# A change to a kernel

A Trainium2 kernel in raw Bass. Each change is traced through the code before it is run; then its result is given, and at the end why.

## The inputs

From the reference program:

~~~python
kernel_name = 'mk_vit_tower_d1_tok_img512_r4_ed41d7'
~~~

The reference program's inputs, by name, type and shape:

~~~text
x: float32 [64, 2, 104, 104]
L0_tok_gamma: float32 [10, 104, 104]
L0_tok_beta: float32 [10, 104, 104]
L0_tok_W: float32 [128, 10, 8, 8]
L0_tok_b: float32 [128]
L0_attn_Wqkv: float32 [1536, 128]
L0_attn_Wout: float32 [128, 512]
L0_attn_bout: float32 [128]
L0_attn_proj: float32 [64, 64]
L0_ffn_Wg: float32 [128, 8]
L0_ffn_W: float32 [8, 128, 512]
L0_ffn_V: float32 [8, 128, 512]
L0_ffn_W2: float32 [8, 512, 128]
~~~

## The kernel

This version passes the check below. Parts that the changes do not touch are left out, as marked.

~~~python
from contextlib import ExitStack
import numpy as np
# ... lines 3 to 8 stand in the diff
ACT = mybir.ActivationFunctionType
AX_X = mybir.AxisListType.X
B, C, S = 64, 2, 104
PATCH, HALF = 8, 4
NP1 = S // PATCH
NP2 = NP1 + 1
TOK = NP1 * NP1
D = 128
HEADS, DH, NF = 8, 64, 64
F, E = 512, 8
NTOK = B * TOK
GI = 8
NG = B // GI
R0, R1 = GI * NP1, GI * NP2
PW = S + 2 * HALF
NPAIR = B // 2
PT = 2 * TOK
CH = 85
# ... lines 27 to 29 left out
TT = 256
NT = (2 * NTOK) // TT + E
RW = D + 2
QS = DH ** -0.5
# ... lines 34 to 40 left out
def constants():
    c = np.zeros((128, NCONST), np.float32)
    def seg(k):
        return c[:, SEG[k][0]:SEG[k][1]]
# ... lines 45 to 48 left out
    seg("sel0")[:R1, :R0] = (p[:R1, None] // NP2 == np.arange(R0)[None] // NP1) / NSTAT
    edge = ((p % NP2 == 0) | (p % NP2 == NP2 - 1)).astype(np.float32)
    seg("wab")[:, 0] = 5 - 2 * edge
# ... lines 52 to 57 stand in the diff
    for ch in (0, 2):
        seg("dup")[CH - 1, 2 * ch:2 * ch + 2] = 100
    seg("tri")[:] = p[:, None] < p[None]
    seg("ones")[:] = 1
    for ch in range(4):
# ... lines 63 to 71 left out
def at_least(eng, sem, value):
    if not (isinstance(value, int) and value <= 0):
        eng.wait_ge(sem, value)
# ... lines 75 to 79 left out
def build(nc, x, gamma, beta, convw, convb, wqkv, wout, bout, proj, wg, ffw, ffv, ffw2, const, out):
    with ExitStack() as ctx:
        cst = ctx.enter_context(nc.sbuf_tensor("cst", [128, NCONST], F32))
        counts = ctx.enter_context(nc.sbuf_tensor("counts", [128, E], F32))
        sorted_rows = nc.dram_tensor("sorted_rows", [E * CAP + TT, RW], F32, kind="Internal").ap()
        bank = [ctx.enter_context(nc.psum_tensor(f"bank{i}", [128, 512], F32)) for i in range(8)]
        tokens(nc, x, gamma, beta, convw, convb, wqkv, wout, bout, proj, wg, const, out, cst, counts, sorted_rows, bank)
        experts(nc, ffw, ffv, ffw2, out, cst, counts, sorted_rows, bank)
def tokens(nc, x, gamma, beta, convw, convb, wqkv, wout, bout, proj, wg, const, out, cst, counts, sorted_rows, bank):
    with ExitStack() as ctx:
        def sb(name, shape, dt=F32):
            return ctx.enter_context(nc.sbuf_tensor(name, shape, dt))
        def sem(name):
            return ctx.enter_context(nc.semaphore(name))
# ... lines 94 to 100 stand in the diff
        nrm0 = sb("nrm0", [R0, NP1, D])
        nrm44 = sb("nrm44", [R1, NP2, D])
        colsum = sb("colsum", [R1, 4])
        part = sb("part", [R1, 4])
        imgstat = sb("imgstat", [R1, 2, 2])
        imgtmp = sb("imgtmp", [R1, 2])
        imgvar = sb("imgvar", [R1, 2])
        imgrstd = sb("imgrstd", [R1, 2])
# ... lines 109 to 130 stand in the diff
        mv = sb("mv", [CH, 2, 4, 2])
        rstd = sb("rstd", [CH, 2, 4])
        vare = sb("vare", [CH, 2, 4])
        logit = sb("logit", [CH, 4, E])
# ... lines 135 to 141 left out
        both = sb("both", [CH, 4, E])
        before = sb("before", [CH, 5, E])
        slots = sb("slots", [CH, 4, E])
        pslot = sb("pslot", [CH, 2, 4, E])
# ... lines 146 to 152 stand in the diff
        def s(name):
            if name not in S_:
                S_[name] = sem(name)
            return S_[name]
# ... lines 157 to 161 left out
        pj_raw = big[0:NF, o + 1152:o + 1280].rearrange("p (t d) -> p t d", t=2)
        pjT = big[:, o + 1280:o + 1408]
        woT = big[:, o + 1408:o + 2432].rearrange("p (j h n) -> p j h n", j=4, h=2)
# ... lines 165 to 170 stand in the diff
                for k in range(4):
                    step(4 * g + k, k, g, par, True, not (first and k < 1), not (first and k < 2),
# ... lines 173 to 177 left out
            group(NG - 1, fr=False, par=1)
            for k in range(3):
                step(NPAIR + k, k, NG, 0, False, k < 1, k < 2, True, False)
        def pairs(n):
# ... lines 182 to 190 stand in the diff
        @block.sync
        def _(sp):
            sp.dma_start(cst[:], const).then_inc(s("small_in"), 16)
            sp.dma_start(wc_raw, convw.rearrange("e (g c) y x -> e g (c y x)", g=5)).then_inc(s("small_in"), 16)
            sp.dma_start(qkv_raw[:], wqkv.rearrange("(t j e) d -> e t j d", t=3, e=128)).then_inc(s("small_in"), 16)
            sp.dma_start(wo_raw, wout.rearrange("o (j e) -> o j e", j=4)).then_inc(s("small_in"), 16)
            for t in range(2):
                sp.dma_start(pj_raw[:, t], proj).then_inc(s("small_in"), 16)
            sp.dma_start(wg_sb[:], wg).then_inc(s("small_in"), 16)
            sp.dma_start(bout_sb[:], bout.rearrange("(d a) -> d a", a=1)).then_inc(s("small_in"), 16)
# ... lines 201 to 207 stand in the diff
                    img = x[bass.ds(GI * g + b, 1)].rearrange("b c y x -> (b c) y x")
                    sp.dma_start(raw0[NP1 * b:NP1 * (b + 1)], img.rearrange("c (y k) x -> y c k x", k=PATCH)
# ... lines 210 to 219 left out
            sp.wait_ge(s("pads_zero"), 1)
            load_group(0)
            sp.wait_ge(s("small_in"), 16 * NSMALL)
            pad = K("padrow").rearrange("p (a n) -> p a n", a=2)
            sp.dma_start(out[NTOK:NTOK + TT].rearrange("(a p) n -> p a n", a=2), pad[:, :, 0:D]).then_inc(s("pads_out"), 16)
            sp.dma_start(sorted_rows[E * CAP:E * CAP + TT].rearrange("(a p) n -> p a n", a=2), pad).then_inc(s("pads_out"), 16)
# ... lines 226 to 240 left out
        def _(pe):
# ... lines 242 to 246 left out
            def end(mm):
                mm.then_inc(s("setup_mm"), 1)
            pe.wait_ge(s("small_in"), 16 * NSMALL)
            o_ = begin()
# ... lines 251 to 253 left out
            o_ = begin()
            pe.transpose(o_[:, 0:128], wc_raw[:, 4], ident)
            end(pe.transpose(o_[:, 128:192], pj_raw.rearrange("p t d -> p (t d)"), ident[0:NF, 0:NF]))
            o_ = begin()
# ... lines 258 to 261 left out
            for t in range(2):
                o_ = begin()
# ... lines 264 to 268 left out
            for jj in range(2):
                o_ = begin()
# ... lines 271 to 274 left out
            for q in range(10):
                o_ = begin()
# ... lines 277 to 281 left out
            o_ = begin()
            for g in range(5):
                mm_ = pe.matmul(o_[:, 0:TOK], wct[:, g], bT[:, g].rearrange("p y x -> p (y x)"), start=(g == 0), stop=(g == 4))
            end(mm_)
# ... lines 286 to 293 stand in the diff
                pe.wait_ge(s("norm_done"), 2 * (G + 1))
                at_least(pe, s("front_evac"), NPIECE * G + f)
                src, rows = ((nrm0, R0), (nrm44, R1))[kind]
                for i in range(w):
                    px = px0 + i
                    t = pe.transpose(bank[0][:, rows * i:rows * i + rows], src[:, px], ident[0:rows, 0:rows])
                t.then_inc(s("front_t"), 1)
            image_stats(0)
            for f in range(NPIECE):
                front_piece(0, f)
# ... lines 304 to 309 stand in the diff
                    for q in range(5):
                        t = pe.matmul(bank[1][:, 0:PT], wct[:, q],
# ... lines 312 to 335 stand in the diff
                    for ch in range(4):
# ... lines 337 to 390 stand in the diff
                    for i in range(2):
                        for j in range(4):
                            t = pe.matmul(bank[7][:, TOK * i:TOK * i + TOK], mm[:, pc, i, j, 0:D],
                                          qf[:, pc, j, TOK * i:TOK * i + TOK], start=(j == 0), stop=(j == 3))
                    t.then_inc(s("out_done"), 1)
                if b:
                    if a:
                        pe.wait_ge(s("h1_ready"), n + 1)
                    pe.wait_ge(s("k_exp"), 4 * mb + 4)
                    context(pb, 1, bank[1])
                    pe.wait_ge(s("g_copied"), 2 * mb + 1)
                    context_out(0, 0)
                if c:
                    pe.wait_ge(s("attn_added"), mc + 1)
                    if a:
                        pe.wait_ge(s("ln1_x"), n + 1)
                    for ch in range(4):
                        lo = (ch // 2) * TOK + (ch % 2) * (CH - 1)
                        t = pe.transpose(bank[2][0:CH, D * ch:D * ch + D], h1T[:, (k + 2) % 4, lo:lo + CH], ident)
                    t.then_inc(s("h2t_done"), 1)
# ... lines 411 to 429 stand in the diff
                    t = pe.matmul(o_[:, :], xtok[0:r, p, 2 * i + h], kf[0:r, 2 * i + h], start=(h == 0), stop=(h == 1))
                t.then_inc(s("g_done"), 1)
            def context_out(i, jj):
                o_ = bank[(6, 1)[jj]]
# ... lines 434 to 437 left out
                t.then_inc(s("m_done"), 1)
            steps(pe, step)
        @block.vector
        def _(ve):
            ve.memset(raw44[:], 0.0).then_inc(s("pads_zero"), 1)
# ... lines 443 to 450 stand in the diff
            ve.tensor_copy(wvo[:, :, D:], K("e127").rearrange("p (h g) -> p h g", h=HEADS)).then_inc(s("wvo_ready"), 1)
            item = [0]
# ... lines 453 to 456 left out
            def end(t):
                t.then_inc(s("setup_copied"), 1)
            o_ = begin()
            end(ve.tensor_copy(wct[:, 0:4].rearrange("p g k -> p (g k)"), o_[:, :]))
            o_ = begin()
# ... lines 462 to 465 left out
            o_ = begin()
            for h in range(2):
# ... lines 468 to 481 stand in the diff
                               raw[:, C * g:C * g + C].rearrange("p c k (x i) -> p (c k) x i", i=PATCH)
                               ).then_inc(s("affine_patched"), 1)
            patch_affine(0)
            patch_affine(1)
            for g in range(5):
                o_ = begin()
                end(ve.tensor_copy(gam[:, g], o_[:, 0:TOK].rearrange("p (x y) -> p x y", x=NP1)))
                patch_affine(g + 2)
            for g in range(5):
                o_ = begin()
# ... lines 492 to 494 left out
            o_ = begin()
            end(ve.tensor_scalar(cbeta[:], o_[:, 0:TOK], convb_sb[:, 0:1], None, ALU.add))
            ve.wait_ge(s("setup_copied"), item[0])
            def image_parts(G):
                ve.wait_ge(s("colsum_ready"), 4 * (G + 1))
                sums = colsum[:].rearrange("p (s e) -> p e s", e=2)
                ve.tensor_scalar(part[:, 2:4], sums[:, 0], K("wab")[0:R1, 0:1], None, ALU.mult).then_inc(s("part_a"), 1)
                ve.wait_ge(s("part_a"), G + 1)
                at_least(ve, s("imgstat_done"), G)
                ve.scalar_tensor_tensor(out=part[:, 0:2], in0=sums[:, 1], scalar=K("wab")[0:R1, 1:2], in1=part[:, 2:4],
# ... lines 505 to 511 stand in the diff
                ve.tensor_tensor(imgvar[:], imgstat[:, :, 1], imgtmp[:], ALU.subtract).then_inc(s("imgvar_ready"), 1)
            def image_norm(G):
                ve.wait_ge(s("imgrstd_ready"), G + 1)
# ... lines 515 to 521 left out
            def front_piece(G, f, par):
                kind, px0, w = PIECES[f]
                ve.wait_ge(s("front_t"), NPIECE * G + f + 1)
                n_ = NP1 if kind == 0 else NP2
                src = bank[0][:, 0:GI * n_ * w].rearrange("p (x b y) -> p x b y", x=w, b=GI)
                for q, dy, dx in ([(0, 0, 0)] if kind == 0 else [(1, 1, 0), (2, 1, 1), (3, 0, 0), (4, 0, 1)]):
                    lo, hi = max(px0 - dx, 0), min(px0 + w - dx, NP1)
                    if lo >= hi:
                        continue
                    i0 = lo + dx - px0
                    dst = patches[:, par, q].rearrange("p b (y x) -> p x b y", y=NP1)
                    t = ve.tensor_tensor(dst[:, lo:hi], src[:, i0:i0 + hi - lo, :, dy:dy + NP1],
                                         gam[:, q, lo:hi].unsqueeze(2).to_broadcast([128, hi - lo, GI, NP1]), ALU.mult)
                t.then_inc(s("front_evac"), 1)
# ... lines 536 to 544 left out
            for f in range(NPIECE):
                front_piece(0, f, 0)
            def step(n, k, g, par, a, b, c, d, fr):
# ... lines 548 to 611 stand in the diff
                    for ch in range(4):
# ... lines 613 to 629 stand in the diff
                ve.wait_ge(s("topi_ready"), m + 1)
                ve.tensor_tensor(topf[:], topi[:, :, 0:2], K("dup")[0:CH].rearrange("p (c j) -> p c j", c=4), ALU.add
                                 ).then_inc(s("topf_ready"), 1)
                ve.wait_ge(s("topf_ready"), m + 1)
                for j in range(2):
                    t = ve.tensor_tensor(pick[:, j], K("iota8")[0:CH].unsqueeze(1).to_broadcast([CH, 4, E]),
                                         topf[:, :, j:j + 1].to_broadcast([CH, 4, E]), ALU.is_equal)
                t.then_inc(s("pick_ready"), 1)
                ve.wait_ge(s("pick_ready"), m + 1)
                ve.tensor_tensor(both[:], pick[:, 0], pick[:, 1], ALU.add).then_inc(s("both_ready"), 1)
                ve.wait_ge(s("both_ready"), m + 1)
                for ch in range(4):
                    ve.tensor_tensor(before[:, ch + 1], before[:, ch], both[:, ch], ALU.add).then_inc(s("before_step"), 1)
                    if ch < 3:
                        ve.wait_ge(s("before_step"), 4 * m + ch + 1)
                ve.wait_ge(s("before_step"), 4 * m + 4)
            def place(m, p, scattered):
                ve.wait_ge(s("egap_ready"), m + 1)
                ve.tensor_scalar(esum[:], egap[:], 1.0, None, ALU.add).then_inc(s("esum_ready"), 1)
                ve.wait_ge(s("esum_ready"), m + 1)
                ve.reciprocal(xrow[:, p, 0, :, D], esum[:]).then_inc(s("w0_ready"), 1)
# ... lines 651 to 661 stand in the diff
                ve.tensor_reduce(slotf[:], pslot[:], AX_X, ALU.add).then_inc(s("slotf_ready"), 1)
                ve.wait_ge(s("slotf_ready"), m + 1)
# ... lines 664 to 667 left out
        def _(ac):
            edges = sb("edges", [R1, C * PATCH, 2, HALF])
            edge_out = sb("edge_out", [R1, C * PATCH, 2, HALF])
            def image_sums(G):
                at_least(ac, s("front_t"), NPIECE * G)
                at_least(ac, s("norm_done"), 2 * G)
                at_least(ac, s("part_ready"), G)
                ac.wait_ge(s("raw_in"), 16 * NRAW * (G + 1))
# ... lines 676 to 726 stand in the diff
            def root(dst, src, tmp, eps, half, start, v_done, r_done, turn):
                po.tensor_scalar(tmp, src, eps, 1.0, ALU.add, ALU.mult).then_inc(v_done, 1)
                po.wait_ge(v_done, turn + 1)
                po.tensor_tensor(dst, tmp, half, ALU.pow).then_inc(r_done, 1)
            def image_root(G):
                wait_alone(po, setup_met, (s("imgvar_ready"), G + 1), (s("norm_done"), 2 * G))
                root(imgrstd[:], imgvar[:], imgeps[:], 1e-7, K("mhalf")[0:R1, 0:2], 0, s("imgeps_ready"), s("imgrstd_ready"), G)
# ... lines 734 to 736 left out
            def step(n, k, g, par, a, b, c, d, fr):
                mb, mc, md = n - 1, n - 2, n - 3
                pb, pc, pd = (k + 1) % 2, k % 2, (k + 1) % 2
# ... lines 740 to 747 stand in the diff
                    for ch in range(4):
# ... lines 749 to 752 left out
                if c:
                    wait_alone(po, setup_met, (s("ln2_mv"), 4 * (mc + 1)), (s("ln2_x"), mc))
                    root(rstd[:, 1], mv[:, 1, :, 1], vare[:, 1], 1e-5, K("mhalf")[0:CH], 0, s("ln2_vare"), s("ln2_rstd"), mc)
                    wait_alone(po, setup_met, (s("ln2_x"), mc + 1), (s("tok_next"), mc))
                    po.tensor_copy(xrow[:, pc, 1, :, 0:D], xrow[:, pc, 0, :, 0:D]).then_inc(s("row_ready"), 1)
                    for j in range(2):
# ... lines 759 to 764 stand in the diff
def experts(nc, ffw, ffv, ffw2, out, cst, counts, sorted_rows, bank):
    with ExitStack() as ctx:
        def sb(name, shape, dt=F32):
            return ctx.enter_context(nc.sbuf_tensor(name, shape, dt))
        def K(k):
            return cst[:, SEG[k][0]:SEG[k][1]]
# ... lines 771 to 788 left out
        xT = sb("xT_e", [128, 2, TT])
# ... lines 790 to 795 left out
        def s(name):
            if name not in S_:
                S_[name] = ctx.enter_context(nc.semaphore(name))
            return S_[name]
# ... lines 800 to 940 left out
        def _(po):
# ... lines 942 to 947 left out
            def add(t, p):
# ... lines 949 to 978 left out
~~~

## The check

Each version is built for the chip and then run in the instruction-level simulator with its race detector on. The run must end, and the outputs must be finite and agree with the reference within bounds. A version can fail by a data race, a semaphore race, a deadlock, NaN or inf, wrong values, a read of memory that it has not written, or a refusal by the build. The simulator fills memory that was never written with NaN and refuses most reads of bytes that still belong to an earlier tile. The race detector takes semaphore waits and drains, with what follows from them, as order. Queue order serves between TensorE's matmuls and transposes, except in the row-tile case below; on another engine it does not order a compute instruction's write after an earlier compute instruction's read, whatever the distance. It also counts as data races, when nothing orders them, two engines on one PSUM bank and 32-partition quadrant, reads included; two matmuls from different row tiles of one tiling mode into one bank and quadrant; and two Pool instructions in which different Q7 cores both read or both write the same 16 partitions, the cores being counted from each operand's start partition. A wait on an engine's compute instruction covers its earlier compute instructions. Most reads of SBUF or PSUM bytes last written under another tensor's name are refused, padding included.

## Change 1, to the kernel above

~~~diff
--- before.py
+++ after.py
@@ -3,6 +3,7 @@
 import concourse.bass as bass
 from concourse import mybir
 F32 = mybir.dt.float32
+F32R = mybir.dt.float32r
 U32 = mybir.dt.uint32
 I32 = mybir.dt.int32
 ALU = mybir.AluOpType
@@ -52,6 +53,7 @@
     seg("wab")[:, 1] = edge - 2
     for h in range(HEADS):
         seg("selr")[h, h * NF:(h + 1) * NF] = 1
+        seg("selr")[32 + h, h * NF:(h + 1) * NF] = 1
         seg("e127")[D - 1, h * HEADS + h] = 1
     seg("iota8")[:] = np.arange(8)
     seg("iotacap")[:] = np.arange(8) * CAP
@@ -94,7 +96,6 @@
         def K(k):
             return cst[:, SEG[k][0]:SEG[k][1]]
         ident, ones, tri = K("ident"), K("ones"), K("tri")
-        selr = K("selr").rearrange("p (j f) -> p j f", j=4)
         patches = sb("patches", [128, 2, 5, GI, TOK])
         raw0 = sb("raw0", [R0, C, PATCH, S])
         raw44 = sb("raw44", [R1, C, PATCH, PW])
@@ -109,22 +110,30 @@
         gam = sb("gam", [128, 5, NP1, NP1])
         cbeta = sb("cbeta", [128, TOK])
         wct = sb("wct", [128, 5, D])
-        wqp = sb("wqp", [128, HEADS * NF])
-        wkp = sb("wkp", [128, HEADS * NF])
+        wqp = sb("wqp", [128, 2, HEADS * NF], F32R)
+        wkp = sb("wkp", [128, 2, HEADS * NF], F32R)
+        pick_head = sb("pick_head", [40, 4, 128], F32R)
         wvo = sb("wvo", [128, HEADS, D + HEADS])
         wg_sb = sb("wg_sb", [128, E])
         bout_sb = sb("bout_sb", [128, 1])
         convb_sb = sb("convb_sb", [128, 1])
         h1T = sb("h1T", [128, 4, PT])
         xtok = sb("xtok", [CH, 2, 4, D])
-        xT = sb("xT", [128, 2, PT])
-        qf = sb("qf", [128, 2, 4, PT])
-        kf = sb("kf", [CH, 4, HEADS * NF])
-        gT = sb("gT", [128, 2, HEADS * NF])
-        mm = sb("mm", [128, 2, 2, 4, D + HEADS])
+        xT = sb("xT", [128, 2, 2, 384], F32R)
+        attn = sb("attn", [128, 8 * PT + 6 * HEADS * NF + 16 * (D + HEADS) + 8 * D])
+        taken = [0]
+        def piece(width, rows=128):
+            taken[0] += width
+            return attn[0:rows, taken[0] - width:taken[0]]
+        qf = piece(8 * PT).rearrange("p (s j t) -> p s j t", s=2, j=4)
+        kf = piece(4 * HEADS * NF, CH).rearrange("p (c n) -> p c n", c=4)
+        gT = piece(2 * HEADS * NF).rearrange("p (i n) -> p i n", i=2)
+        mm = piece(16 * (D + HEADS)).rearrange("p (s i j n) -> p s i j n", s=2, i=2, j=4)
+        h2 = piece(8 * D, CH).rearrange("p (s c n) -> p s c n", s=2, c=4)
+        braw = attn[0:NP1, 0:5 * C * PATCH * S].rearrange("p (c k x) -> p c k x", c=5 * C, k=PATCH)
         dsum = sb("dsum", [HEADS, PT])
         rden = sb("rden", [HEADS, PT])
-        h2 = sb("h2", [CH, 2, 4, D])
+        rparts = sb("rparts", [40, PT], F32R)
         xrow = sb("xrow", [CH, 2, 2, 4, RW])
         x2T = sb("x2T", [128, PT])
         bns = sb("bns", [CH, 2, 4, 6])
@@ -146,7 +155,7 @@
         slotf = sb("slotf", [CH, 2, 4])
         sloti = sb("sloti", [CH, 2, 2, 4], U32)
         tokid = sb("tokid", [CH, 4])
-        braw = sb("braw", [NP1, 5 * C, PATCH, S])
+        zeros = sb("zeros", [128, 384])
         big = patches[:].rearrange("p s g b t -> p (s g b t)")
         graw = big[0:NP1, 0:5 * C * PATCH * S].rearrange("p (c k x) -> p c k x", c=5 * C, k=PATCH)
         S_ = {}
@@ -165,6 +174,9 @@
         bT = big[:, o + 2432:o + 3277].rearrange("p (g y x) -> p g y x", g=5, y=NP1)
         wv_c = big[:, o + 3277:o + 3789].rearrange("p (j d) -> p j d", j=4)
         qkv_raw = sb("qkv_raw", [128, 3, 4, D])
+        logits = bank[7][:, 344:344 + 4 * E]
+        ranks = bank[7][:, 376:376 + 5 * E]
+        image_sum = bank[7][0:R1, 416:420]
         block = ctx.enter_context(nc.Block())
         def steps(eng, step):
             def group(g, first=False, fr=True, par=0):
@@ -182,9 +194,7 @@
             return min(n, NPAIR) if isinstance(n, int) else n
         PIECES = [(0, 0, 4), (0, 4, 4), (0, 8, 4), (0, 12, 1), (1, 0, 4), (1, 4, 4), (1, 8, 4), (1, 12, 2)]
         NPIECE = len(PIECES)
-        TURN = {0: [], 1: [0, 1, 2], 2: [3, 4, 5], 3: [6, 7]}
-        def pieces_by(g, k, fr):
-            return NPIECE * (g + 1) + (TURN[k][-1] + 1 if TURN[k] else 0) if fr else NPIECE * NG
+        TURN = {0: [], 1: [], 2: [0, 1, 2, 3], 3: [4, 5, 6, 7]}
         NRAW = 3 * GI + 4
         NSMALL = 10
         setup_met = (s("small_in"), 16 * NSMALL)
@@ -201,7 +211,7 @@
             sp.dma_start(convb_sb[:], convb.rearrange("(d a) -> d a", a=1)).then_inc(s("small_in"), 16)
             sp.dma_start(tokid[:], const[0:CH, SEG["tok"][0]:SEG["tok"][1]]).then_inc(s("small_in"), 16)
             sp.dma_start(graw, gamma.rearrange("c (y k) x -> y c k x", k=PATCH)).then_inc(s("gamma_in"), 16)
-            sp.dma_start(braw[:], beta.rearrange("c (y k) x -> y c k x", k=PATCH)).then_inc(s("beta_in"), 16)
+            sp.dma_start(braw, beta.rearrange("c (y k) x -> y c k x", k=PATCH)).then_inc(s("beta_in"), 16)
             def load_group(g):
                 at_least(sp, s("norm_done"), 2 * g)
                 for b in range(GI):
@@ -286,8 +296,8 @@
             pe.wait_ge(s("setup_copied"), item[0])
             def image_stats(G):
                 pe.wait_ge(s("part_ready"), G + 1)
-                pe.matmul(bank[0][0:R1, 504:506], K("sel44")[0:R1], part[:, 0:2], start=True, stop=True)
-                pe.matmul(bank[0][0:R1, 506:508], K("sel0")[0:R1], part[:, 0:2], start=True, stop=True
+                pe.matmul(image_sum[:, 0:2], K("sel44")[0:R1], part[:, 0:2], start=True, stop=True)
+                pe.matmul(image_sum[:, 2:4], K("sel0")[0:R1], part[:, 0:2], start=True, stop=True
                           ).then_inc(s("imgstat_done"), 1)
             def front_piece(G, f):
                 kind, px0, w = PIECES[f]
@@ -304,6 +314,33 @@
             def step(n, k, g, par, a, b, c, d, fr):
                 mb, mc, md = n - 1, n - 2, n - 3
                 pb, pc, pd = (k + 1) % 2, k % 2, (k + 1) % 2
+                def front(i):
+                    if fr and len(TURN[k]) > i:
+                        front_piece(g + 1, TURN[k][i])
+                def broadcast(j):
+                    pe.matmul(bank[(7, 1)[j % 2]][:, 0:PT], pick_head[:, j], rparts[:], start=True, stop=True
+                              ).then_inc(s("bc_done"), 1)
+                def k_tokens(j):
+                    lo = (j // 2) * TOK + (j % 2) * (CH - 1)
+                    products(bank[4 + j % 2][:, :], lambda a_: xT[:, pb, a_, lo:lo + 128], lambda a_: wkp[:, a_]
+                             ).then_inc(s("k_mm"), 1)
+                def q_feature(j):
+                    products(bank[4 + j % 2][:, 0:PT], lambda a_: wqp[:, a_, 128 * j:128 * j + 128],
+                             lambda a_: xT[:, pb, a_, 0:PT]).then_inc(s("q_mm"), 1)
+                if b:
+                    pe.wait_ge(s("xT_low"), mb + 1)
+                    at_least(pe, s("k_exp"), 4 * mb)
+                    for j in range(2):
+                        q_feature(j)
+                if c:
+                    pe.wait_ge(s("m_evac"), 4 * (mc + 1))
+                    pe.wait_ge(s("q_exp"), 4 * (mc + 1))
+                    at_least(pe, s("attn_added"), mc)
+                    for i in range(2):
+                        for j in range(4):
+                            t = pe.matmul(bank[7][0:HEADS, TOK * i:TOK * i + TOK], mm[:, pc, i, j, D:],
+                                          qf[:, pc, j, TOK * i:TOK * i + TOK], start=(j == 0), stop=(j == 3))
+                    t.then_inc(s("d8_done"), 1)
                 if a:
                     pe.wait_ge(s("front_evac"), NPIECE * (g + 1))
                     at_least(pe, s("m_evac"), 4 * (n - 1))
@@ -312,24 +349,14 @@
                                       patches[:, par, q, 2 * k:2 * k + 2].rearrange("p b t -> p (b t)"),
                                       start=(q == 0), stop=(q == 4))
                     t.then_inc(s("conv_done"), 1)
-                if c:
-                    pe.wait_ge(s("m_evac"), 4 * (mc + 1))
-                    pe.wait_ge(s("q_exp"), 4 * (mc + 1))
-                    at_least(pe, s("attn_added"), mc)
-                    for i in range(2):
-                        for j in range(4):
-                            t = pe.matmul(bank[7][0:HEADS, TOK * i:TOK * i + TOK], mm[:, pc, i, j, D:],
-                                          qf[:, pc, j, TOK * i:TOK * i + TOK], start=(j == 0), stop=(j == 3))
-                    t.then_inc(s("d8_done"), 1)
+                if b:
+                    for j in range(2, 4):
+                        pe.wait_ge(s("q_exp"), 4 * mb + j - 1)
+                        q_feature(j)
                 if d:
                     pe.wait_ge(s("ln2_x"), md + 1)
-                    pe.wait_ge(s("xT_copied"), pairs(n))
+                    pe.wait_ge(s("xT_low"), pairs(n))
                     transpose_tokens(lambda ch, r: xrow[0:r, pd, 0, ch, 0:D], s("x2t_done"))
-                if b:
-                    pe.wait_ge(s("xT_copied"), mb + 1)
-                    at_least(pe, s("k_exp"), 4 * mb)
-                    for j in range(2):
-                        q_feature(mb, pb, j)
                 if a:
                     pe.wait_ge(s("h1_ready"), n + 1)
                     at_least(pe, s("h2_copied"), n - 2)
@@ -337,54 +364,48 @@
                         lo = (ch // 2) * TOK + (ch % 2) * (CH - 1)
                         t = pe.transpose(bank[2][0:CH, D * ch:D * ch + D], h1T[:, k, lo:lo + CH], ident)
                     t.then_inc(s("h1t_done"), 1)
-                if b:
-                    for j in range(2, 4):
-                        pe.wait_ge(s("q_exp"), 4 * mb + j - 1)
-                        q_feature(mb, pb, j)
-                if fr:
-                    at_least(pe, s("rank_read"), n - 3)
-                    if k == 0:
-                        image_stats(g + 1)
-                    for f in TURN[k]:
-                        front_piece(g + 1, f)
+                front(0)
                 if d:
                     pe.wait_ge(s("x2T_copied"), md + 1)
-                    pe.wait_ge(s("front_evac"), pieces_by(g, k, fr))
-                    if fr and k == 0:
-                        pe.wait_ge(s("imgstat_read"), g + 2)
+                    at_least(pe, s("logit_read"), md)
                     for ch in range(4):
                         lo = (ch // 2) * TOK + (ch % 2) * (CH - 1)
-                        t = pe.matmul(bank[0][0:CH, E * ch:E * ch + E], x2T[:, lo:lo + CH], wg_sb[:], start=True, stop=True)
+                        t = pe.matmul(logits[0:CH, E * ch:E * ch + E], x2T[:, lo:lo + CH], wg_sb[:], start=True, stop=True)
                     t.then_inc(s("logit_done"), 1)
                 if c:
                     pe.wait_ge(s("rden_ready"), mc + 1)
-                for j in range(4):
-                    if c:
-                        if j:
-                            pe.wait_ge(s("qn_done"), 4 * mc + j)
-                        pe.matmul(bank[7][:, 0:PT], selr[0:HEADS, j], rden[:], start=True, stop=True).then_inc(s("bc_done"), 1)
-                    if b:
-                        if j < 2:
-                            pe.wait_ge(s("q_exp"), 4 * mb + 3 + j)
-                        else:
-                            pe.wait_ge(s("k_exp"), 4 * mb + j - 1)
-                        lo = (j // 2) * TOK + (j % 2) * (CH - 1)
-                        pe.matmul(bank[4 + j % 2][0:CH, :], xT[:, pb, lo:lo + CH], wkp[:], start=True, stop=True
-                                  ).then_inc(s("k_mm"), 1)
+                    broadcast(0)
+                    if a:
+                        pe.wait_ge(s("h1_ready"), n + 1)
+                    broadcast(1)
+                if b:
+                    for j in range(2):
+                        pe.wait_ge(s("q_exp"), 4 * mb + 3 + j)
+                        k_tokens(j)
+                front(1)
+                if b:
+                    for j in range(2, 4):
+                        pe.wait_ge(s("k_exp"), 4 * mb + j - 1)
+                        k_tokens(j)
+                if c:
+                    for j in range(2, 4):
+                        pe.wait_ge(s("qn_done"), 4 * mc + j - 1)
+                        broadcast(j)
+                if b:
+                    pe.wait_ge(s("x_ones"), mb + 1)
+                    pe.wait_ge(s("k_exp"), 4 * mb + 2)
+                    at_least(pe, s("m_evac"), 4 * mb)
+                    context(pb, 0, bank[6])
                 if a:
                     pe.wait_ge(s("ln1_x"), n + 1)
                     at_least(pe, s("x2T_copied"), n - 2)
                     transpose_tokens(lambda ch, r: xtok[0:r, pc, ch], s("xt_done"))
-                if b:
-                    pe.wait_ge(s("x_ones"), mb + 1)
-                    pe.wait_ge(s("k_exp"), 4 * mb + 2)
-                    at_least(pe, s("m_evac"), 4 * mb)
-                    context(pb, 0, bank[6])
+                front(2)
                 if d:
                     pe.wait_ge(s("before_step"), 4 * (md + 1))
-                    pe.wait_ge(s("logit_read"), md + 1)
-                    pe.matmul(bank[0][:, 0:5 * E], ones[0:CH], before[:].rearrange("p c e -> p (c e)"), start=True, stop=False)
-                    pe.matmul(bank[0][:, 0:4 * E], tri[0:CH], both[:].rearrange("p c e -> p (c e)"), start=False, stop=True
+                    at_least(pe, s("rank_read"), md)
+                    pe.matmul(ranks[:, :], ones[0:CH], before[:].rearrange("p c e -> p (c e)"), start=True, stop=False)
+                    pe.matmul(ranks[:, 0:4 * E], tri[0:CH], both[:].rearrange("p c e -> p (c e)"), start=False, stop=True
                               ).then_inc(s("rank_done"), 1)
                 if c:
                     pe.wait_ge(s("qn_done"), 4 * mc + 4)
@@ -411,19 +432,24 @@
                 if b:
                     pe.wait_ge(s("g_copied"), 2 * mb + 2)
                     context_out(0, 1)
+                front(3)
+                if fr and k == 1:
+                    image_stats(g + 1)
+                if b:
                     pe.wait_ge(s("m_evac"), 4 * mb + 1)
                     context_out(1, 0)
                     pe.wait_ge(s("m_evac"), 4 * mb + 2)
                     context_out(1, 1)
+            def products(o_, left, right):
+                pe.matmul(o_, left(0), right(0), start=True, stop=False)
+                pe.matmul(o_, left(0), right(1), start=False, stop=False)
+                return pe.matmul(o_, left(1), right(0), start=False, stop=True)
             def transpose_tokens(src, done):
                 for ch in range(4):
                     r = HALF_ROWS[ch % 2]
                     lo = (ch // 2) * TOK + (ch % 2) * (CH - 1)
                     t = pe.transpose(bank[3][:, lo:lo + r], src(ch, r), ident[0:r, 0:r])
                 t.then_inc(done, 1)
-            def q_feature(m, p, j):
-                pe.matmul(bank[4 + j % 2][:, 0:PT], wqp[:, 128 * j:128 * j + 128], xT[:, p], start=True, stop=True
-                          ).then_inc(s("q_mm"), 1)
             def context(p, i, o_):
                 for h in range(2):
                     r = HALF_ROWS[h]
@@ -443,8 +469,16 @@
             ve.memset(pjT, 0.0).then_inc(s("setup_zero"), 1)
             ve.memset(woT, 0.0).then_inc(s("setup_zero"), 1)
             ve.memset(before[:], 0.0).then_inc(s("setup_zero"), 1)
+            ve.memset(zeros[:], 0.0).then_inc(s("setup_zero"), 1)
             ve.wait_ge(s("small_in"), 16 * NSMALL)
-            ve.wait_ge(s("setup_zero"), 3)
+            ve.wait_ge(s("setup_zero"), 4)
+            ve.tensor_copy(rparts[:], zeros[0:40, 0:PT])
+            for p in range(2):
+                for a_ in range(2):
+                    t = ve.tensor_copy(xT[:, p, a_], zeros[:])
+            t.then_inc(s("parts_zero"), 1)
+            ve.wait_ge(s("parts_zero"), 1)
+            ve.tensor_copy(pick_head[:], K("selr")[0:40].rearrange("p (j f) -> p j f", j=4))
             for j in range(4):
                 t = ve.tensor_scalar(wv_c[:, j], qkv_raw[:, 2, j], qkv_raw[:, 2, j, D - 1:D], None, ALU.subtract)
             t.then_inc(s("wv_centred"), 1)
@@ -468,14 +502,19 @@
                 t = ve.tensor_copy(woT[64 * h:64 * h + 64, :, h], o_[64 * h:64 * h + 64, :].rearrange("p (j n) -> p j n", j=4))
             end(t)
             o_ = begin()
-            end(ve.tensor_scalar(wqp[:], o_[:, :], QS, None, ALU.mult))
+            ve.tensor_scalar(wqp[:, 0], o_[:, :], QS, None, ALU.mult).then_inc(s("high_weights"), 1)
+            ve.wait_ge(s("high_weights"), 1)
+            end(ve.scalar_tensor_tensor(out=wqp[:, 1], in0=o_[:, :], scalar=QS, in1=wqp[:, 0].bitcast(F32),
+                                        op0=ALU.mult, op1=ALU.subtract))
             o_ = begin()
-            end(ve.tensor_copy(wkp[:], o_[:, :]))
+            ve.tensor_copy(wkp[:, 0], o_[:, :]).then_inc(s("high_weights"), 1)
+            ve.wait_ge(s("high_weights"), 2)
+            end(ve.tensor_tensor(wkp[:, 1], o_[:, :], wkp[:, 0].bitcast(F32), ALU.subtract))
             for jj in range(2):
                 o_ = begin()
                 end(ve.tensor_copy(wvo[:, 4 * jj:4 * jj + 4, 0:D], o_[:, :].rearrange("p (h n) -> p h n", h=4)))
             def patch_affine(q):
-                raw, g = ((graw, q), (braw[:], q - 5))[q // 5]
+                raw, g = ((graw, q), (braw, q - 5))[q // 5]
                 if q % 5 == 0:
                     ve.wait_ge(s(("gamma_in", "beta_in")[q // 5]), 16)
                 ve.tensor_copy((nrm0, nrm44)[q % 2][0:NP1, 0:NP1].rearrange("p x (k i) -> p k x i", i=PATCH),
@@ -505,7 +544,7 @@
                                         op0=ALU.mult, op1=ALU.add).then_inc(s("part_ready"), 1)
             def image_var(G):
                 ve.wait_ge(s("imgstat_done"), G + 1)
-                ve.tensor_copy(imgstat[:], bank[0][0:R1, 504:508].rearrange("p (l s) -> p l s", l=2)).then_inc(s("imgstat_read"), 1)
+                ve.tensor_copy(imgstat[:], image_sum[:, :].rearrange("p (l s) -> p l s", l=2)).then_inc(s("imgstat_read"), 1)
                 ve.wait_ge(s("imgstat_read"), G + 1)
                 ve.tensor_tensor(imgtmp[:], imgstat[:, :, 0], imgstat[:, :, 0], ALU.mult).then_inc(s("mean_squared"), 1)
                 ve.wait_ge(s("mean_squared"), G + 1)
@@ -548,64 +587,72 @@
                 mb, mc, md = n - 1, n - 2, n - 3
                 pb, pc, pd = (k + 1) % 2, k % 2, (k + 1) % 2
                 half = lambda off: 2 * g + (k + off) // 2
+                def front(i):
+                    if fr and len(TURN[k]) > i:
+                        if TURN[k][i] == 0:
+                            at_least(ve, s("conv_done"), 4 * g)
+                        front_piece(g + 1, TURN[k][i], 1 - par)
+                def normalise(j):
+                    ve.wait_ge(s("bc_done"), 4 * mc + j + 1)
+                    ve.tensor_tensor(qf[:, pc, j], qf[:, pc, j], bank[(7, 1)[j % 2]][:, 0:PT], ALU.mult).then_inc(s("qn_done"), 1)
+                if c:
+                    ve.wait_ge(s("d8_done"), mc + 1)
+                    ve.tensor_scalar(dsum[:], bank[7][0:HEADS, 0:PT], 1e-6, None, ALU.add).then_inc(s("dsum_ready"), 1)
+                    ve.wait_ge(s("dsum_ready"), mc + 1)
+                    ve.reciprocal(rden[:], dsum[:]).then_inc(s("rden_whole"), 1)
+                    ve.wait_ge(s("rden_whole"), mc + 1)
+                    ve.tensor_copy(rparts[0:HEADS], rden[:]).then_inc(s("rden_high"), 1)
+                    ve.wait_ge(s("rden_high"), mc + 1)
+                    ve.tensor_tensor(rparts[32:32 + HEADS], rden[:], rparts[0:HEADS].bitcast(F32), ALU.subtract
+                                     ).then_inc(s("rden_ready"), 1)
                 if a:
                     ve.wait_ge(s("conv_done"), n + 1)
                     at_least(ve, s("h2t_done"), n - 3)
                     ve.tensor_tensor(h1T[:, k].rearrange("p (b t) -> p b t", b=2),
                                      bank[1][:, 0:PT].rearrange("p (b t) -> p b t", b=2),
                                      cbeta[:].unsqueeze(1).to_broadcast([128, 2, TOK]), ALU.add).then_inc(s("h1_ready"), 1)
-                if c:
-                    ve.wait_ge(s("d8_done"), mc + 1)
-                    ve.tensor_scalar(dsum[:], bank[7][0:HEADS, 0:PT], 1e-6, None, ALU.add).then_inc(s("dsum_ready"), 1)
-                    ve.wait_ge(s("dsum_ready"), mc + 1)
-                    ve.reciprocal(rden[:], dsum[:]).then_inc(s("rden_ready"), 1)
-                if fr and k == 0:
-                    image_parts(g + 1)
-                if a:
                     ve.wait_ge(s("h1t_done"), n + 1)
                     norm_stats(lambda ch: bank[2][0:CH, D * ch:D * ch + D], 0, n, s("ln1_bn"), s("ln1_mv"))
+                if d:
+                    best(md)
+                if c:
+                    normalise(0)
+                    normalise(1)
+                front(0)
+                if a:
                     ve.wait_ge(s("ln1_rstd"), n + 1)
                     at_least(ve, s("g_done"), 2 * (n - 1))
                     for ch in range(4):
                         t = ve.tensor_scalar(xtok[:, pc, ch], bank[2][0:CH, D * ch:D * ch + D], mv[:, 0, ch, 0:1],
                                              rstd[:, 0, ch:ch + 1], ALU.subtract, ALU.mult)
                     t.then_inc(s("ln1_x"), 1)
-                if fr:
-                    if k == 0:
-                        image_var(g + 1)
-                    if k == 1:
-                        at_least(ve, s("conv_done"), 4 * g)
-                    for f in TURN[k]:
-                        front_piece(g + 1, f, 1 - par)
                 if d:
                     choose(md)
                 if c:
-                    for j in range(4):
-                        ve.wait_ge(s("bc_done"), 4 * mc + j + 1)
-                        ve.tensor_tensor(qf[:, pc, j], qf[:, pc, j], bank[7][:, 0:PT], ALU.mult).then_inc(s("qn_done"), 1)
+                    normalise(2)
+                    normalise(3)
+                front(1)
+                if fr and k == 1:
+                    image_parts(g + 1)
                 if d:
                     place(md, pd, 128 * half(-3))
+                if a:
+                    ve.wait_ge(s("xt_done"), n + 1)
+                    ve.memset(xtok[:, pc, :, D - 1:D], 1.0).then_inc(s("x_ones"), 1)
+                    ve.wait_ge(s("xT_high"), n + 1)
+                    ve.tensor_tensor(xT[:, pc, 1, 0:PT], bank[3][:, 0:PT], xT[:, pc, 0, 0:PT].bitcast(F32), ALU.subtract
+                                     ).then_inc(s("xT_low"), 1)
+                front(2)
                 if c:
                     ve.wait_ge(s("out_done"), mc + 1)
                     ve.scalar_tensor_tensor(out=h1T[:, (k + 2) % 4], in0=bank[7][:, 0:PT], scalar=bout_sb[:, 0:1],
                                             in1=h1T[:, (k + 2) % 4], op0=ALU.add, op1=ALU.add).then_inc(s("attn_added"), 1)
-                if b:
-                    at_least(ve, s("out_done"), mb - 1)
-                    for f in range(4):
-                        ve.wait_ge(s("m_done"), 4 * mb + f + 1)
-                        i, jj = f // 2, f % 2
-                        ve.tensor_copy(mm[:, pb, i, 2 * jj:2 * jj + 2],
-                                       bank[(6, 1)[jj]][:, 0:2 * (D + HEADS)].rearrange("p (j n) -> p j n", j=2)
-                                       ).then_inc(s("m_evac"), 1)
-                        if a and f == 0:
-                            ve.wait_ge(s("xt_done"), n + 1)
-                            ve.memset(xtok[:, pc, :, D - 1:D], 1.0).then_inc(s("x_ones"), 1)
-                elif a:
-                    ve.wait_ge(s("xt_done"), n + 1)
-                    ve.memset(xtok[:, pc, :, D - 1:D], 1.0).then_inc(s("x_ones"), 1)
-                if c:
                     ve.wait_ge(s("h2_copied"), mc + 1)
                     norm_stats(lambda ch: h2[:, pc, ch], 1, mc, s("ln2_bn"), s("ln2_mv"))
+                front(3)
+                if fr and k == 1:
+                    image_var(g + 1)
+                if c:
                     ve.wait_ge(s("ln2_rstd"), mc + 1)
                     at_least(ve, s(f"scattered{pc}"), 128 * half(-2))
                     at_least(ve, s("x2t_done"), mc - 1)
@@ -613,17 +660,17 @@
                         t = ve.tensor_scalar(xrow[:, pc, 0, ch, 0:D], h2[:, pc, ch], mv[:, 1, ch, 0:1],
                                              rstd[:, 1, ch:ch + 1], ALU.subtract, ALU.mult)
                     t.then_inc(s("ln2_x"), 1)
-                if fr and k == 0:
+                if fr and k == 1:
                     image_norm(g + 1)
-            def choose(m):
-                p = None
+            def best(m):
                 ve.wait_ge(s("logit_done"), m + 1)
-                ve.tensor_copy(logit[:], bank[0][0:CH, 0:4 * E].rearrange("p (c e) -> p c e", c=4)).then_inc(s("logit_read"), 1)
+                ve.tensor_copy(logit[:], logits[0:CH, :].rearrange("p (c e) -> p c e", c=4)).then_inc(s("logit_read"), 1)
                 wait_alone(ve, setup_met, (s("logit_read"), m + 1))
                 for ch in range(4):
                     ve.max(top[:, ch], logit[:, ch]).then_inc(s("top_ready"), 1)
                 ve.wait_ge(s("top_ready"), 4 * m + 4)
                 ve.tensor_tensor(gap[:], top[:, :, 1], top[:, :, 0], ALU.subtract).then_inc(s("gap_ready"), 1)
+            def choose(m):
                 for ch in range(4):
                     t = ve.max_index(topi[:, ch], top[:, ch], logit[:, ch])
                 t.then_inc(s("topi_ready"), 1)
@@ -651,11 +698,11 @@
                 ve.wait_ge(s("w0_ready"), m + 1)
                 ve.tensor_tensor(xrow[:, p, 1, :, D], egap[:], xrow[:, p, 0, :, D], ALU.mult).then_inc(s("w1_ready"), 1)
                 ve.wait_ge(s("rank_done"), m + 1)
-                ranks = bank[0][:, 0:5 * E].rearrange("p (c e) -> p c e", c=5)
-                ve.tensor_tensor(slots[:], ranks[0:CH, 0:4], K("iotacap")[0:CH].unsqueeze(1).to_broadcast([CH, 4, E]), ALU.add
+                rank = ranks[:, :].rearrange("p (c e) -> p c e", c=5)
+                ve.tensor_tensor(slots[:], rank[0:CH, 0:4], K("iotacap")[0:CH].unsqueeze(1).to_broadcast([CH, 4, E]), ALU.add
                                  ).then_inc(s("slots_ready"), 1)
-                ve.tensor_copy(counts[:], ranks[:, 4]).then_inc(s("counts_ready"), 1)
-                ve.tensor_copy(before[0:1, 0], ranks[0:1, 4]).then_inc(s("rank_read"), 1)
+                ve.tensor_copy(counts[:], rank[:, 4]).then_inc(s("counts_ready"), 1)
+                ve.tensor_copy(before[0:1, 0], rank[0:1, 4]).then_inc(s("rank_read"), 1)
                 ve.wait_ge(s("slots_ready"), m + 1)
                 ve.tensor_tensor(pslot[:], slots[:].unsqueeze(1).to_broadcast([CH, 2, 4, E]), pick[:], ALU.mult).then_inc(s("pslot_ready"), 1)
                 ve.wait_ge(s("pslot_ready"), m + 1)
@@ -676,51 +723,69 @@
                 rows = raw44[:].rearrange("p c k x -> p (c k) x")
                 for e_, lo in ((0, HALF), (1, S)):
                     ac.activation(edges[:, :, e_], rows[:, :, lo:lo + HALF], ACT.Copy).then_inc(s("edges_ready"), 1)
-                ac.activation(nrm44[:].rearrange("p x n -> p (x n)"), raw44[:].rearrange("p c k x -> p (c k x)"), ACT.Copy, accum_out=colsum[:, 0:1]).then_inc(s("colsum_ready"), 1)
+                ac.activation(nrm44[:].rearrange("p x n -> p (x n)"), raw44[:].rearrange("p c k x -> p (c k x)"), ACT.Copy,
+                              accum_out=colsum[:, 0:1]).then_inc(s("colsum_ready"), 1)
                 ac.wait_ge(s("edges_ready"), 2 * (G + 1))
                 ac.activation(edge_out[:], edges[:], ACT.Copy, accum_out=colsum[:, 1:2]).then_inc(s("colsum_ready"), 1)
+            def image_squares(G):
                 ac.wait_ge(s("colsum_ready"), 4 * G + 2)
-                ac.activation(nrm44[:].rearrange("p x n -> p (x n)"), raw44[:].rearrange("p c k x -> p (c k x)"), ACT.Square, accum_out=colsum[:, 2:3]).then_inc(s("colsum_ready"), 1)
+                ac.activation(nrm44[:].rearrange("p x n -> p (x n)"), raw44[:].rearrange("p c k x -> p (c k x)"), ACT.Square,
+                              accum_out=colsum[:, 2:3]).then_inc(s("colsum_ready"), 1)
                 ac.activation(edge_out[:], edges[:], ACT.Square, accum_out=colsum[:, 3:4]).then_inc(s("colsum_ready"), 1)
             ac.wait_ge(s("setup_mm"), 17)
             image_sums(0)
+            image_squares(0)
             def step(n, k, g, par, a, b, c, d, fr):
                 mb, mc, md = n - 1, n - 2, n - 3
                 pb, pc, pd = (k + 1) % 2, k % 2, (k + 1) % 2
+                def m_copy(f):
+                    i, jj = f // 2, f % 2
+                    ac.wait_ge(s("m_done"), 4 * mb + f + 1)
+                    ac.copy(mm[:, pb, i, 2 * jj:2 * jj + 2],
+                            bank[(6, 1)[jj]][:, 0:2 * (D + HEADS)].rearrange("p (j n) -> p j n", j=2)).then_inc(s("m_evac"), 1)
+                if b:
+                    at_least(ac, s("out_done"), mb - 1)
+                    for j in range(4):
+                        ac.wait_ge(s("q_mm"), 4 * mb + j + 1)
+                        ac.activation(qf[:, pb, j], bank[4 + j % 2][:, 0:PT], ACT.Exp).then_inc(s("q_exp"), 1)
                 if d:
                     ac.wait_ge(s("x2t_done"), md + 1)
                     at_least(ac, s("logit_done"), md)
                     ac.copy(x2T[:], bank[3][:, 0:PT]).then_inc(s("x2T_copied"), 1)
-                if b:
-                    at_least(ac, s("out_done"), mb - 1)
-                    for j in range(4):
-                        ac.wait_ge(s("q_mm"), 4 * mb + j + 1)
-                        ac.activation(qf[:, pb, j], bank[4 + j % 2][:, 0:PT], ACT.Exp).then_inc(s("q_exp"), 1)
-                if fr and k == 0:
+                if fr and k == 1:
                     image_sums(g + 1)
+                if b:
+                    at_least(ac, s("g_done"), 2 * mb)
+                    for ch in range(4):
+                        ac.wait_ge(s("k_mm"), 4 * mb + ch + 1)
+                        ac.activation(kf[:, ch], bank[4 + ch % 2][0:CH, :], ACT.Exp).then_inc(s("k_exp"), 1)
                 if d:
                     ac.wait_ge(s("gap_ready"), md + 1)
                     at_least(ac, s("w1_ready"), md)
                     ac.activation(egap[:], gap[:], ACT.Exp).then_inc(s("egap_ready"), 1)
-                if b:
-                    at_least(ac, s("g_done"), 2 * mb)
-                    for ch in range(4):
-                        ac.wait_ge(s("k_mm"), 4 * mb + ch + 1)
-                        ac.activation(kf[:, ch], bank[4 + ch % 2][0:CH, :], ACT.Exp).then_inc(s("k_exp"), 1)
+                if fr and k == 1:
+                    image_squares(g + 1)
+                if b:
+                    at_least(ac, s("m_done"), 4 * mb)
+                    ac.wait_ge(s("g_done"), 2 * mb + 1)
+                    ac.copy(gT[:, 0], bank[6][:, :]).then_inc(s("g_copied"), 1)
                 if a:
                     ac.wait_ge(s("xt_done"), n + 1)
                     at_least(ac, s("k_mm"), 4 * (n - 1))
-                    ac.copy(xT[:, pc], bank[3][:, 0:PT]).then_inc(s("xT_copied"), 1)
-                if b:
-                    at_least(ac, s("m_done"), 4 * mb)
-                    for i in range(2):
-                        ac.wait_ge(s("g_done"), 2 * mb + i + 1)
-                        ac.copy(gT[:, i], bank[(6, 1)[i]][:, :]).then_inc(s("g_copied"), 1)
+                    ac.copy(xT[:, pc, 0, 0:PT], bank[3][:, 0:PT]).then_inc(s("xT_high"), 1)
+                if b:
+                    ac.wait_ge(s("g_done"), 2 * mb + 2)
+                    ac.copy(gT[:, 1], bank[1][:, :]).then_inc(s("g_copied"), 1)
+                    at_least(ac, s("out_done"), mb - 1)
+                    m_copy(0)
                 if c:
                     ac.wait_ge(s("h2t_done"), mc + 1)
                     at_least(ac, s(f"h2_out{pc}"), 64 * (2 * g + (k - 2) // 2))
                     at_least(ac, s("ln2_x"), mc - 1)
                     ac.copy(h2[:, pc].rearrange("p c n -> p (c n)"), bank[2][0:CH, :]).then_inc(s("h2_copied"), 1)
+                if b:
+                    for f in range(1, 4):
+                        m_copy(f)
             steps(ac, step)
         @block.gpsimd
         def _(po):
@@ -740,8 +805,6 @@
                 if a:
                     wait_alone(po, setup_met, (s("ln1_mv"), 4 * (n + 1)), (s("ln1_x"), n))
                     root(rstd[:, 0], mv[:, 0, :, 1], vare[:, 0], 1e-5, K("mhalf")[0:CH], 0, s("ln1_vare"), s("ln1_rstd"), n)
-                if fr and k == 0:
-                    image_root(g + 1)
                 if d:
                     wait_alone(po, setup_met, (s("sloti_ready"), md + 1), (s("w1_ready"), md + 1),
                                (s("row_ready"), 3 * (md + 1)))
@@ -759,6 +822,8 @@
                         po.tensor_copy(xrow[:, pc, j, :, D + 1], tokid[:]).then_inc(s("row_ready"), 1)
                     wait_alone(po, setup_met, (s("row_ready"), 3 * (mc + 1)))
                     po.tensor_scalar(tokid[:], tokid[:], float(PT), 1.0, ALU.add, ALU.mult).then_inc(s("tok_next"), 1)
+                if fr and k == 1:
+                    image_root(g + 1)
             steps(po, step)
             for q in range(2):
                 po.wait_ge(s(f"scattered{q}"), NPAIR // 2 * 128)
~~~

### Trace

1. The diff, hunk by hunk.
- `F32R` is added. `selr` gains rows 32 to 39.
- `wqp`, `wkp`, `xT` become float32r with a high and a low part. `pick_head` [40,4,128], `rparts` [40,338] and `zeros` are new.
- `qf`, `kf`, `gT`, `mm`, `h2` and `braw` become views of one tensor `attn`.
- `logits`, `ranks`, `image_sum` move from bank 0 to bank 7, columns 344:376, 376:416, 416:420.
- `TURN` changes and `pieces_by` goes.
- PE: `products` (three matmuls), `broadcast` into banks 7 and 1, step reordered, `image_stats` at k == 1.
- DVE: zero fill, weight split, `rparts`, `xT_low`, `best` split from `choose`.
- ACT: takes the `mm` copies, writes `xT_high`, `image_squares` split off.
- Pool: `image_root` moves to the end of step k == 1.

2. `attn` and space. Widths: 2704 + 2048 + 1024 + 2176 + 1024 = 8976. The declared width is 8·338 + 6·512 + 16·136 + 8·128 = 8976, which agrees. `braw` takes 5·2·8·104 = 8320 columns, which fits. `braw` shrinks away as a tensor (33280 bytes), against growth of about 13 KiB, so space falls. `braw` is read by `patch_affine` before `setup_copied`; PE waits `setup_copied`, and ACT writes `qf` only after `q_mm`. That chain closes the alias.

3. float32r operands. `xT[:, pb, a_, lo:lo + 128]` has lo at most 169 + 84 = 253, ending at 381 < 384; the columns past 338 are zero-filled in setup. `rparts` rows 8 to 31 are zeroed by `tensor_copy(rparts[:], zeros...)` after `setup_zero` 4. The subtract into `rparts[32:40]` has both SBUF inputs at partition 0. Whether the builder accepts DVE and ACT writes of float32r, the Trainium skill does not say; this stays an open risk of refusal.

4. Bank 7 now holds four users. The Trainium skill, "PSUM — Partial Sum Buffer", states that two engines on one bank and quadrant collide even on disjoint columns, and the check counts it so. Each PE write and each DVE read of bank 7 needs an order. PE order in step n: d8, logits, `broadcast(0)`, `broadcast(2)`, ranks, out, `image_stats`. DVE order: `dsum`, `best`, `normalise(0)`, `normalise(2)`, `place`, `attn_added`, `image_var`.

5. d8 write against earlier DVE reads. d8 of step n waits `m_evac`, `q_exp` (both ACT) and `at_least(pe, s("attn_added"), mc)`, which is the DVE add of step n−1. That covers the DVE's earlier `place` and `normalise` reads of step n−1. It does not cover `image_var`, which stands after `attn_added` in the DVE step. Step 8 follows this.

6. Logits write against the `dsum` read. In step n = 3 (md = 0, mc = 1) the DVE runs `tensor_scalar(dsum[:], bank[7][0:HEADS, 0:PT], ...)` after `d8_done` 2. PE then writes `logits[0:CH]`, quadrants 0 to 2 of bank 7. Its waits are `x2T_copied` (ACT) and `logit_read` md, from the step before. Before it, PE waits `h1_ready` n+1 for the `h1T` transposes, and the DVE increments `h1_ready` after the `dsum` read; a wait on a DVE instruction covers its earlier ones. With `a` true this closes. With `a` false (tail steps n = 32, 33, where c is true for k < 2) that wait is skipped. In n = 32 PE's waits before logits are `xT_low` 32, `k_exp`, `m_evac`, `q_exp`, `attn_added` 30, `ln2_x` 30, `x2T_copied` 30, `logit_read` 29. All DVE counts among them come from step 31 or earlier. ACT's `x2T_copied` follows `x2t_done` and `logit_done`, both PE. No printed line orders that logits write with the `dsum` read: an open race at the tail.

7. `broadcast(0)` against `best`. PE issues the logits matmuls, then `pe.wait_ge(s("rden_ready"), mc + 1)` and `broadcast(0)` writing `bank[7][:, 0:PT]`, all four quadrants. The DVE increments `rden_ready` at the top of its step, before `best`. `best(md)` waits `logit_done` md+1 and reads `logits[0:CH]` in bank 7. Is that read ordered with `broadcast(0)`? Run n = 3 (k = 3, md = 0, mc = 1):
- PE: logits, `logit_done` = 1; wait `rden_ready` ≥ 2; `broadcast(0)`, `bc_done` = 5.
- DVE: `rden_ready` = 2; `h1_ready` = 4; `norm_stats`; wait `logit_done` ≥ 1; read of columns 344:376, `logit_read` = 1; then `normalise(0)` waits `bc_done` ≥ 5.
The read follows the logits matmul only, not `broadcast(0)`, since `bc_done` is first awaited after it. `broadcast(0)` follows `rden_ready`, `h1_ready` n+1 and, through `front(0)`, `at_least(pe, s("front_evac"), NPIECE * G + f)`. For g = 0, k = 3 that is f = 4, value 12: piece 3 of group 1, evacuated in step 2. None of these reaches `best` of step 3. The only `logit_read` wait on PE is `at_least(..., md)`, 0 here, and the old `pe.wait_ge(s("logit_read"), md + 1)` was removed. The left-out `norm_stats` waits on `ln1_bn`, a DVE count by its name, and runs before `logit_done` is awaited; no PE line after `broadcast(0)` can be its subject on the printed names. A PE write and a DVE read share bank 7, quadrants 0 to 2, with no order between them. The same holds at n = 17 and n = 33.

8. `image_stats` at k == 1, step n = 5. PE writes `image_sum` after the `bank[2]` transposes that wait `attn_added` mc+1, so the DVE's add is covered. The DVE's `image_var` reads bank 7 after `imgstat_done`. PE's d8 in step 6 waits `xT_low` 6 and `attn_added` 4, both issued before `image_var` in step 5. No `imgstat_read` wait is left on PE, so this is a second bank 7 race. At n = 1 the same pair exists: step 2 has c true (mc = 0), and d8 writes quadrant 0 with `attn_added` skipped, while `image_var(1)` of step 1 reads partitions 0 to 111. `m_evac` 4 comes from ACT, behind `m_done`, which is PE. This pair is met even before step 7's.

9. Deadlock check on that path. `image_stats(1)` waits `part_ready` 2; the DVE's `image_parts` waits `colsum_ready` 8 from ACT's `image_squares`, which sits behind `k_mm` waits that PE meets earlier in the step. `image_sums(1)` needs `front_t` 8, `norm_done` 2, `part_ready` 1 and `raw_in`, all from the prologue and the load. No cycle forms there.

10. Bank 1. `broadcast(1)` follows `h1_ready` n+1, `broadcast(3)` follows `qn_done` 4mc+2, and `context(pb, 1, bank[1])` follows `qn_done` 4mc+4. These close.

11. Weighing. Steps 7 and 8 each give an unordered PE write and DVE read on one quadrant of bank 7, independent of schedule, first at n = 1/2 and n = 3; step 6 adds a tail case. A build refusal over float32r would come earlier but rests on nothing printed. The forecast is a data race on bank 7.

Verdict before the run: it fails with a data race (chance of passing: 4 in 100).

### Result

The version failed with a data race.

~~~text
PsumBankConflict: PSUM bank conflict (core 0): PE WRITE(bank7) and the earlier DVE READ(bank7) both use PSUM bank 7, partitions 0-31, and nothing orders them: the earlier instruction is DVE instruction #109 and engine PE is only synchronized with DVE instructions through #108.
Prior Instruction I-3572 : DVE TensorCopy wait:S[imgstat_done]>=2 out=[dt.float32@imgstat_set:[[4, 112], [1, 4]]] in=[dt.float32@bank7_set+416:[[512, 112], [1, 4]]]  update:S[imgstat_read]++1
Current Instruction I-1079 :  PE Matmult wait:S[q_exp]>=4 out=[dt.float32@bank7_set:[[512, 8], [1, 169]]] in=[dt.float32@attn_set:[[8976, 128], [1, 169]], dt.float32@attn_set+5904:[[8976, 128], [1, 8]]] start_tensor_calc=True stop_tensor_calc=False tile_size=(128, 32) tile_position=(0, 0) 
~~~

## Trying a fix

Step 8 found it: DVE #109 is `image_var(1)` reading column 416, the PE write is step 2's d8, covering DVE through #108. Bank 7 also needs waits for steps 6 and 7, and for `ranks` after `normalise(2)` and the output matmuls after `place`, both unordered.

~~~diff
--- before.py
+++ after.py
@@ -337,4 +337,6 @@
                     pe.wait_ge(s("q_exp"), 4 * (mc + 1))
                     at_least(pe, s("attn_added"), mc)
+                    if fr and k == 2:
+                        pe.wait_ge(s("imgstat_read"), g + 2)
                     for i in range(2):
                         for j in range(4):
@@ -369,4 +371,6 @@
                     pe.wait_ge(s("x2T_copied"), md + 1)
                     at_least(pe, s("logit_read"), md)
+                    if c:
+                        pe.wait_ge(s("rden_ready"), mc + 1)
                     for ch in range(4):
                         lo = (ch // 2) * TOK + (ch % 2) * (CH - 1)
@@ -375,4 +379,6 @@
                 if c:
                     pe.wait_ge(s("rden_ready"), mc + 1)
+                    if d:
+                        pe.wait_ge(s("logit_read"), md + 1)
                     broadcast(0)
                     if a:
@@ -404,4 +410,6 @@
                 if d:
                     pe.wait_ge(s("before_step"), 4 * (md + 1))
+                    if c:
+                        pe.wait_ge(s("qn_done"), 4 * mc + 3)
                     at_least(pe, s("rank_read"), md)
                     pe.matmul(ranks[:, :], ones[0:CH], before[:].rearrange("p c e -> p (c e)"), start=True, stop=False)
@@ -410,4 +418,6 @@
                 if c:
                     pe.wait_ge(s("qn_done"), 4 * mc + 4)
+                    if d:
+                        pe.wait_ge(s("rank_read"), md + 1)
                     for i in range(2):
                         for j in range(4):
~~~

Each PE write into bank 7 now follows the last DVE read before it: `imgstat_read`, `rden_ready`, `logit_read`, `qn_done` and `rank_read` all come from instructions whose own inputs PE has already issued, and the waits that stand ahead of them on the DVE need nothing that PE issues later, so no cycle forms. `imgstat_read` reaches g + 2 at the end of the DVE step with k == 1. What remains at risk is a fault hidden behind this one, in left-out lines or in the float32r values. A pass is likely. Chance of passing: 77 in 100.

The patched version passed the check.

The run confirms that the five waits together close the fault under the check; no hunk was tested alone, and the patched version was not run on a chip. It cures the fault: `image_sum`, `logits` and `ranks` stay in bank 7. PE now holds `broadcast(0)` for the `best` read and the output matmuls for the `rank_read` copy. The text before the patch calls `ranks` after `normalise(2)` unordered without limit. That pair is open only at `k` 0 and 1 and in steps without `fr`. At the other steps `front(2)` already waits for a piece that the DVE evacuates after `normalise(3)`. No other unordered pair on bank 7 shows in the printed lines; parts of the setup and of the expert stage, which also use the banks, are left out.

## Why change 1 failed

The Trainium skill, "PSUM — Partial Sum Buffer", gives the rule that decides the case: two engines on one bank and quadrant collide even on disjoint columns. A chip is harmed when the two overlap in time: the page reports a collision error and mostly wrong data for the reader. Before the change the sums lay in bank 0, and PE waited `imgstat_read` g + 2 before its logits writes there.

The trace in hindsight. Step 8 decided it: it named `image_var(1)` of step 1 against the d8 write of step 2 and ranked that pair first.

Step 2's "growth of about 13 KiB" is high: 2048 + 2048 + 2048 + 3440 + 1352 + 1536 = 12472 bytes, about 12 KiB.

Step 4 listed the users of bank 7, but the trace did not follow two of its pairs: `ranks` after `normalise(2)`, and the output matmuls after `place`. Step 7 guessed the left-out `norm_stats` from names, and took d as true at n = 3 from a left-out argument. The races of steps 6 and 7 were not shown by a run of their own; the patched version orders them. The float32r doubt of step 3 is settled: the build accepted it, and the values passed.

To carry over. When a small result is moved into spare columns of a PSUM bank that other instructions use, list every PE write and every DVE or ACT read or write of that bank and quadrant in step order, including across the step boundary. For each pair on two engines, two reads included, find the wait or chain of waits that orders it; disjoint columns give no protection, and an `at_least` wait at count 0 is skipped.
